# Bi-level routing attention block in raw Bass: ordering of the per-region output normalisation on the Vector engine

A Trainium2 kernel in raw Bass, reviewed for correctness before it was run.

## The reference

~~~python
import numpy as np
import jax
import jax.numpy as jnp
def _softmax(x, axis=-1):
    return jax.nn.softmax(x, axis=axis)
def _gelu(x):
    return jax.nn.gelu(x, approximate=True)
def _silu(x):
    return jax.nn.silu(x)
def _sigmoid(x):
    return jax.nn.sigmoid(x)
def _layernorm(x, axis=-1, eps=1e-05):
    m = jnp.mean(x, axis=axis, keepdims=True)
    v = jnp.var(x, axis=axis, keepdims=True)
    return (x - m) / jnp.sqrt(v + eps)
def _scatter_add(tgt, idx, src, axis=0):
    return tgt.at[idx].add(src)
def _segment_sum(src, seg, n):
    return jax.ops.segment_sum(src, seg, n)
kernel_name = 'mk_conv_preact_d1_conv_nhwc512_r2_c3d0ce'
def setup_inputs(seed: int=0):
    np.random.seed(seed)
    _w = jnp.asarray
    def _rec_inputs():
        import jax
        import jax.numpy as jnp
        _gk = jax.random.key(seed)
        x = -0.0003957 + 1 * jax.random.normal(jax.random.fold_in(_gk, 1), (8, 56, 56, 256), jnp.float32)
        return x
    x = _rec_inputs()
    def _L0_conv_setup():
        import jax, jax.numpy as jnp
        import numpy as np
        DIM = 256
        HEADS = 8
        HEAD_DIM = DIM // HEADS
        N_WIN = 7
        TOPK = 4
        SCALE = DIM ** (-0.5)
        def _grid2seq(t, rs):
            B, C, H, W = t.shape
            rh, rw = (H // rs[0], W // rs[1])
            t = t.reshape(B, HEADS, HEAD_DIM, rh, rs[0], rw, rs[1])
            t = t.transpose(0, 1, 3, 5, 4, 6, 2)
            return (t.reshape(B, HEADS, rh * rw, rs[0] * rs[1], HEAD_DIM), rh, rw)
        def _seq2grid(t, rh, rw, rs):
            B, m, nreg, _, d = t.shape
            t = t.reshape(B, m, rh, rw, rs[0], rs[1], d)
            t = t.transpose(0, 1, 6, 2, 4, 3, 5)
            return t.reshape(B, m * d, rh * rs[0], rw * rs[1])
        key = jax.random.key(seed)
        ks = jax.random.split(key, 7)
        B, H, W = (8, 56, 56)
        x = jax.random.normal(ks[0], (B, H, W, DIM), dtype=jnp.float32)
        qkv_w = jax.random.normal(ks[1], (3 * DIM, DIM), dtype=jnp.float32) * DIM ** (-0.5)
        qkv_b = jnp.zeros((3 * DIM,), dtype=jnp.float32)
        lepe_w = jax.random.normal(ks[2], (DIM, 1, 3, 3), dtype=jnp.float32) * 0.1
        lepe_b = jnp.zeros((DIM,), dtype=jnp.float32)
        out_w = jax.random.normal(ks[3], (DIM, DIM), dtype=jnp.float32) * DIM ** (-0.5)
        out_b = jnp.zeros((DIM,), dtype=jnp.float32)
        return {'x': x, 'qkv_w': qkv_w, 'qkv_b': qkv_b, 'lepe_w': lepe_w, 'lepe_b': lepe_b, 'out_w': out_w, 'out_b': out_b}
    _L0_conv_all = _L0_conv_setup()
    _L0_conv_in = {k: v for k, v in _L0_conv_all.items() if k in ('qkv_w', 'qkv_b', 'lepe_w', 'lepe_b', 'out_w', 'out_b')}
    del _L0_conv_all
    return {'x': x, 'L0_conv_qkv_w': _L0_conv_in['qkv_w'], 'L0_conv_qkv_b': _L0_conv_in['qkv_b'], 'L0_conv_lepe_w': _L0_conv_in['lepe_w'], 'L0_conv_lepe_b': _L0_conv_in['lepe_b'], 'L0_conv_out_w': _L0_conv_in['out_w'], 'L0_conv_out_b': _L0_conv_in['out_b']}
def reference(x, L0_conv_qkv_w, L0_conv_qkv_b, L0_conv_lepe_w, L0_conv_lepe_b, L0_conv_out_w, L0_conv_out_b):
    import jax
    import jax.numpy as jnp
    def _L0_conv_ref(x, qkv_w, qkv_b, lepe_w, lepe_b, out_w, out_b):
        import jax, jax.numpy as jnp
        import numpy as np
        DIM = 256
        HEADS = 8
        HEAD_DIM = DIM // HEADS
        N_WIN = 7
        TOPK = 4
        SCALE = DIM ** (-0.5)
        def _grid2seq(t, rs):
            B, C, H, W = t.shape
            rh, rw = (H // rs[0], W // rs[1])
            t = t.reshape(B, HEADS, HEAD_DIM, rh, rs[0], rw, rs[1])
            t = t.transpose(0, 1, 3, 5, 4, 6, 2)
            return (t.reshape(B, HEADS, rh * rw, rs[0] * rs[1], HEAD_DIM), rh, rw)
        def _seq2grid(t, rh, rw, rs):
            B, m, nreg, _, d = t.shape
            t = t.reshape(B, m, rh, rw, rs[0], rs[1], d)
            t = t.transpose(0, 1, 6, 2, 4, 3, 5)
            return t.reshape(B, m * d, rh * rs[0], rw * rs[1])
        xc = x.transpose(0, 3, 1, 2)
        N, C, H, W = xc.shape
        rs = (H // N_WIN, W // N_WIN)
        qkv = jnp.einsum('nchw,oc->nohw', xc, qkv_w) + qkv_b[None, :, None, None]
        q, k, v = jnp.split(qkv, 3, axis=1)
        def pool(t):
            t = t.reshape(N, C, N_WIN, rs[0], N_WIN, rs[1])
            return t.mean(axis=(3, 5))
        q_r = jax.lax.stop_gradient(pool(q)).transpose(0, 2, 3, 1).reshape(N, N_WIN * N_WIN, C)
        k_r = jax.lax.stop_gradient(pool(k)).reshape(N, C, N_WIN * N_WIN)
        a_r = q_r @ k_r
        _, idx_r = jax.lax.top_k(a_r, TOPK)
        idx_r = jnp.broadcast_to(idx_r[:, None], (N, HEADS, N_WIN * N_WIN, TOPK))
        qs, rh, rw = _grid2seq(q, rs)
        ks_, _, _ = _grid2seq(k, rs)
        vs, _, _ = _grid2seq(v, rs)
        bsz, nh, kv_nreg, kv_rsz, hd = ks_.shape
        q_nreg = qs.shape[2]
        idx = idx_r[:, :, :, :, None, None]
        key_g = jnp.take_along_axis(ks_[:, :, None], idx, axis=3)
        val_g = jnp.take_along_axis(vs[:, :, None], idx, axis=3)
        key_g = key_g.reshape(bsz, nh, q_nreg, TOPK * kv_rsz, hd)
        val_g = val_g.reshape(bsz, nh, q_nreg, TOPK * kv_rsz, hd)
        attn = jnp.einsum('bhnqd,bhnkd->bhnqk', qs * SCALE, key_g)
        attn = jax.nn.softmax(attn, axis=-1)
        out = jnp.einsum('bhnqk,bhnkd->bhnqd', attn, val_g)
        out = _seq2grid(out, rh, rw, rs)
        lepe = jax.lax.conv_general_dilated(v, lepe_w, window_strides=(1, 1), padding='SAME', feature_group_count=DIM, dimension_numbers=('NCHW', 'OIHW', 'NCHW'))
        lepe = lepe + lepe_b[None, :, None, None]
        out = out + lepe
        out = jnp.einsum('nchw,oc->nohw', out, out_w) + out_b[None, :, None, None]
        return out.transpose(0, 2, 3, 1)
    def _gn(v, G=32, eps=1e-05):
        B_, H_, W_, C_ = v.shape
        g = v.reshape(B_, H_, W_, G, C_ // G)
        m = jnp.mean(g, axis=(1, 2, 4), keepdims=True)
        s = jnp.var(g, axis=(1, 2, 4), keepdims=True)
        return ((g - m) / jnp.sqrt(s + eps)).reshape(v.shape)
    def _ln_c(v, eps=1e-06):
        m = jnp.mean(v, axis=-1, keepdims=True)
        s = jnp.var(v, axis=-1, keepdims=True)
        return (v - m) / jnp.sqrt(s + eps)
    def _ln_t(v, eps=1e-05):
        m = jnp.mean(v, axis=-1, keepdims=True)
        s = jnp.var(v, axis=-1, keepdims=True)
        return (v - m) / jnp.sqrt(s + eps)
    def _to_tokens(v):
        B_, H_, W_, C_ = v.shape
        return v.reshape(B_, H_ * W_, C_)
    def _from_tokens(t, like):
        return t.reshape(like.shape)
    x = x + _L0_conv_ref(_gn(x), L0_conv_qkv_w, L0_conv_qkv_b, L0_conv_lepe_w, L0_conv_lepe_b, L0_conv_out_w, L0_conv_out_b)
    return x
_drawn_inputs = setup_inputs
def setup_inputs(seed=0):
    import zlib
    import numpy as np
    out = dict(_drawn_inputs(seed))
    spreads = {'L0_conv_qkv_b': (0.0, 0.1), 'L0_conv_lepe_b': (0.0, 0.1), 'L0_conv_out_b': (0.0, 0.1)}
    factors = {}
    for name, (base, spread) in spreads.items():
        noise = np.random.default_rng([zlib.crc32(name.encode()), seed]).standard_normal(out[name].shape)
        drawn = base * np.exp(spread * noise) if base else spread * noise
        out[name] = jnp.asarray(drawn.astype(out[name].dtype))
    for name, factor in factors.items():
        out[name] = (out[name] * factor).astype(out[name].dtype)
    return out
~~~

## The kernel before

This version failed with a data race:

~~~text
RaceCondition: Single-core race (core 0)
WRITE(o_norm) without proper synchronization with prior op READ(o_norm) which is DVE instruction #112, but this WRITE is only synchronized with DVE instructions through #111.
Prior Instruction I-46061 : DVE TensorTensor wait:S[lepe_begun]>=7 out=[dt.float32@o_row_set:[[1792, 128], [56, 16], [1, 8]]] in=[dt.float32@o_norm_set:[[128, 128], [1, 128]], dt.float32@lepe_set:[[6272, 128], [3136, 2], [56, 8], [1, 8]]] op=AluOpType.add  update:S[o_row_done]++1
Current Instruction I-46069 : DVE TensorTensor wait:S[attn_done]>=2 out=[dt.float32@o_norm_set:[[128, 128], [1, 128]]] in=[dt.float32@bank6_set:[[512, 128], [1, 128]], dt.float32@recips_t_set:[[128, 128], [1, 128]]] op=AluOpType.mult  update:S[o_normed]++1
~~~

~~~python
from contextlib import ExitStack
import concourse.bass as bass
from concourse import mybir
F32 = mybir.dt.float32
U32 = mybir.dt.uint32
I32 = mybir.dt.int32
ALU = mybir.AluOpType
ACT = mybir.ActivationFunctionType
AX = mybir.AxisListType
P = 128
NB, H, W, C = 8, 56, 56, 256
HEADS, HD = 8, 32
NWIN, TOPK = 7, 4
RS = H // NWIN
RT = RS * RS
NREG = NWIN * NWIN
ROW = RS * W
TOK = H * W
KC = C // P
HG = P // HD
KEYS = TOPK * RT
CH = KEYS // P
TT = 2 * W
NT = ROW // TT
PADW = W + 2
GROUP = C // 32
EPS = 1e-5
SCALE = C ** -0.5
TAPS = 9
EARLY_TAPS = 3
LATE = KC * (TAPS - EARLY_TAPS)
X_TILES = KC * NWIN
X_AHEAD = 8
IN_A = 6
LAST = NWIN - 1
STEPS = (1, 1, 0, 1, 1, 1, 1)
STEPS_OF_LAST = (1, 1, 1, 0, 1, 1, 1)
IDX_BITS = 6
BY_DMA = (0, 1, 3)
BY_POOL = 2
SLOTS = 3
K_SLOTS = 2
ALL = NB * NREG
ROWS = NB * NWIN
def attention_kernel(nc, x, w_qkv, w_out, b_qkv, b_out, w_tap, b_tap, ident_d, group_d, out):
    x_rows = x.rearrange("g (j p) c -> g p j c", p=TT)
    out_rows = out.rearrange("g (j p) c -> g p j c", p=TT)
    x_img = x.rearrange("(b r) (j p) c -> b p (r j) c", b=NB, p=TT)
    with ExitStack() as ctx:
        def sb(name, shape, dt=F32):
            return ctx.enter_context(nc.sbuf_tensor(name, shape, dt))
        def sem(name):
            return ctx.enter_context(nc.semaphore(name))
        wqkv = sb("wqkv", [P, KC, 3 * C])
        wout = sb("wout", [P, KC, C])
        bqkv = sb("bqkv", [P, 3 * KC])
        bq_scaled = sb("bq_scaled", [P, KC])
        bout = sb("bout", [TT, C])
        taps = sb("taps", [P, KC, TAPS])
        btap = sb("btap", [P, KC])
        ident = sb("ident", [P, P])
        group = sb("group", [P, P])
        x_tok = sb("x_tok", [P, NWIN * NT * C])
        x_in = x_tok[0:TT, :].rearrange("p (t c) -> p t c", c=C)
        v_pad = x_tok[:, 0:KC * PADW * PADW].rearrange("p (k r c) -> p k r c", k=KC, r=PADW)
        xn = sb("xn", [P, KC, TOK])
        k_all = sb("k_all", [P, KC, TOK])
        v_tok = sb("v_tok", [RT, NREG, C])
        lepe = sb("lepe", [P, KC, TOK])
        q_row = sb("q_row", [P, 2, KC, NWIN, RT])
        o_row = sb("o_row", [P, 2, KC, ROW])
        resid = sb("resid", [TT, 2, NT, C])
        probs = sb("probs", [P, HG, KEYS])
        v_row = probs[:, :, :].rearrange("p a b -> p (a b)")[:, 0:KC * ROW].rearrange("p (k t) -> p k t", k=KC)
        o_norm = sb("o_norm", [P, P])
        recips = sb("recips", [P, HG, HD])
        recips_t = sb("recips_t", [P, P])
        probs_t = sb("probs_t", [P, 2, 2, 2 * CH * P])
        k_sel = sb("k_sel", [P, K_SLOTS, KC, KEYS])
        v_sel = sb("v_sel", [P, SLOTS, CH, C])
        tap_products = [probs_t[:, 0, :, 0:ROW], o_row[:, 0, :, :]]
        neg_max = sb("neg_max", [P, 2, HG])
        denom = sb("denom", [P, 2, HG])
        rdenom = sb("rdenom", [P, 2, HG])
        stats = sb("stats", [P, KC, NWIN, 6])
        mv = sb("mv", [P, KC, 2])
        dev = sb("dev", [P, KC])
        var2 = sb("var2", [P, KC])
        rstd = sb("rstd", [P, KC])
        neg_half = sb("neg_half", [P, KC])
        shift = sb("shift", [P, KC])
        x_sum = probs_t[:, 1, 0, 0:KC * NREG].rearrange("p (k r) -> p k r", k=KC)
        qk_mean = probs_t[:, 1, 0, 128:128 + 2 * KC * NREG].rearrange("p (m r) -> p m r", m=2 * KC)
        affinity = probs_t[0:NREG, 1, 0, 384:384 + NREG]
        top = sb("top", [NREG, 8])
        top_idx = sb("top_idx", [NREG, 8], U32)
        packed_idx = sb("packed_idx", [NREG, TOPK], I32)
        idx_row = sb("idx_row", [1, NREG], I32)
        s_bank = ctx.enter_context(nc.psum_tensor("s_bank", [P, HG, 512], F32))
        bank = [s_bank[:, i, :] for i in range(HG)]
        bank += [ctx.enter_context(nc.psum_tensor(f"bank{i}", [P, 512], F32)) for i in range(HG, 8)]
        weights_in, x_in_done, idx_in = sem("weights_in"), sem("x_in_done"), sem("idx_in")
        v_sel_done, k_sel_done = sem("v_sel_done"), sem("k_sel_done")
        v_sel_in = [sem(f"v_sel_in{i}") for i in range(SLOTS)]
        resid_in = [sem(f"resid_in{i}") for i in range(2)]
        out_stored = [sem(f"out_stored{i}") for i in range(2)]
        resid_ready = sem("resid_ready")
        dve_self = sem("dve_self")
        setup_done, zeros_done = sem("setup_done"), sem("zeros_done")
        x_turned, x_evac, stats_done, mean_done, mean_taken, var_done = map(
            sem, ("x_turned", "x_evac", "stats_done", "mean_done", "mean_taken", "var_done"))
        var_ready, scale_ready, row_normed, region_sums = map(
            sem, ("var_ready", "scale_ready", "row_normed", "region_sums"))
        var_eps, rstd_ready = sem("var_eps"), sem("rstd_ready")
        v_proj, k_proj, v_evac, k_evac, v_turned, v_tok_evac, pad_clear, pad_evac = map(
            sem, ("v_proj", "k_proj", "v_evac", "k_evac", "v_turned", "v_tok_evac", "pad_clear", "pad_evac"))
        means_proj, means_evac, affinity_done, top_done, lepe_done = map(
            sem, ("means_proj", "means_evac", "affinity_done", "top_done", "lepe_done"))
        v_tok_evac_dve = sem("v_tok_evac_dve")
        taps_done, taps_added, lepe_begun, lepe_step = map(
            sem, ("taps_done", "taps_added", "lepe_begun", "lepe_step"))
        q_proj, q_evac_act, q_evac_dve = sem("q_proj"), sem("q_evac_act"), sem("q_evac_dve")
        scores_done, max_done, exp_done, inv_done, o_normed = map(
            sem, ("scores_done", "max_done", "exp_done", "inv_done", "o_normed"))
        recips_done, recips_turned, recips_evac = map(sem, ("recips_done", "recips_turned", "recips_evac"))
        probs_turned, probs_t_evac, attn_done, o_row_done, out_proj, out_evac = map(
            sem, ("probs_turned", "probs_t_evac", "attn_done", "o_row_done", "out_proj", "out_evac"))
        def by_region(flat):
            return flat.rearrange("p (g r c) -> p r g c", g=NWIN, r=RS)
        def by_image(flat):
            return flat.rearrange("p (r g c) -> p r g c", r=RS, g=NWIN)
        def lepe_row(k, rr):
            return lepe[:, k, rr * ROW:(rr + 1) * ROW].rearrange("p (r c) -> p r c", c=W)
        def tap_input(t, k, rr):
            return v_pad[:, k, rr * RS + t // 3:rr * RS + t // 3 + RS, t % 3:t % 3 + W]
        N_WEIGHTS = 8
        def chosen(eng, r):
            word = eng.value_load(idx_row[0:1, r % NREG:r % NREG + 1])
            return [nc.s_assert_within((word >> (IDX_BITS * j)) & (2 ** IDX_BITS - 1), 0, NREG - 1,
                                       skip_runtime_bounds_check_because="max_index gives one of the 49 regions")
                    for j in range(TOPK)]
        block = ctx.enter_context(nc.Block())
        @block.sync
        def _(sp):
            sp.dma_start(x_in, x_img[0]).then_inc(x_in_done, 16)
            sp.dma_start(ident[:], ident_d).then_inc(weights_in, 16)
            sp.dma_start(group[:], group_d).then_inc(weights_in, 16)
            sp.dma_start(wqkv[:], w_qkv.rearrange("(k p) o -> p k o", p=P)).then_inc(weights_in, 16)
            sp.dma_start(bqkv[:], b_qkv).then_inc(weights_in, 16)
            sp.dma_start(taps[:], w_tap).then_inc(weights_in, 16)
            sp.dma_start(btap[:], b_tap).then_inc(weights_in, 16)
            sp.dma_start(wout[:], w_out.rearrange("(k p) o -> p k o", p=P)).then_inc(weights_in, 16)
            sp.dma_start(bout[:], b_out).then_inc(weights_in, 16)
            def store_row(g):
                sp.wait_ge(out_evac, 2 * g + 2)
                sp.dma_start(out_rows[g], resid[:, g % 2, :, :]).then_inc(out_stored[g % 2], 16)
            def load_resid(g):
                if g >= 2:
                    sp.wait_ge(out_stored[g % 2], 16 * (g // 2))
                sp.dma_start(resid[:, g % 2, :, :], x_rows[g]).then_inc(resid_in[g % 2], 16)
            def select_values(r):
                reg = chosen(sp, r)
                if r >= SLOTS:
                    sp.wait_ge(attn_done, r - SLOTS + 1)
                for j in BY_DMA:
                    half = RT * (j % 2)
                    sp.dma_start(v_sel[half:half + RT, r % SLOTS, j // 2, :],
                                 v_tok[:, bass.ds(reg[j], 1), :]).then_inc(v_sel_in[r % SLOTS], 16)
            for b in range(NB):
                sp.wait_ge(top_done, b + 1)
                if b:
                    sp.wait_ge(attn_done, b * NREG)
                    sp.wait_ge(k_sel_done, b * NREG)
                    sp.wait_ge(v_sel_done, b * NREG)
                sp.dma_start(idx_row[:], packed_idx[:, 0:1]).then_inc(idx_in, 16)
                sp.wait_ge(idx_in, 16 * (b + 1))
                sp.wait_ge(v_tok_evac, 2 * NWIN * (b + 1))
                sp.wait_ge(v_tok_evac_dve, 2 * NWIN * (b + 1))
                for rr in range(NWIN):
                    g = b * NWIN + rr
                    for rc in range(NWIN):
                        select_values(g * NWIN + rc)
                        if rc == 1:
                            load_resid(g)
                        if rc == 6 and rr:
                            store_row(g - 1)
                        if rc == 3 and rr == LAST and b + 1 < NB:
                            sp.wait_ge(lepe_done, NWIN * (b + 1))
                            sp.dma_start(x_in, x_img[b + 1]).then_inc(x_in_done, 16)
                store_row(b * NWIN + LAST)
            for i in range(2):
                sp.wait_ge(out_stored[i], 16 * (ROWS // 2))
        @block.gpsimd
        def _(pool):
            pool.memset(neg_half[:], -0.5).then_inc(zeros_done, 1)
            def add_bias(g):
                pool.wait_ge(resid_in[g % 2], 16 * (g // 2 + 1))
                pool.tensor_tensor(resid[:, g % 2, :, :], resid[:, g % 2, :, :],
                                   bout[:, :].unsqueeze(1).to_broadcast([TT, NT, C]),
                                   ALU.add).then_inc(resid_ready, 1)
            def gather_keys(r, reg):
                if r >= K_SLOTS:
                    pool.wait_ge(scores_done, 2 * (r - K_SLOTS + 1))
                for j in range(TOPK):
                    last = pool.tensor_copy(k_sel[:, r % K_SLOTS, :, RT * j:RT * (j + 1)],
                                            k_all[:, :, bass.ds(reg[j] * RT, RT)])
                last.then_inc(k_sel_done, 1)
            def gather_values(r, reg):
                if r >= SLOTS:
                    pool.wait_ge(attn_done, r - SLOTS + 1)
                pool.tensor_copy(v_sel[0:RT, r % SLOTS, 1, :],
                                 v_tok[:, bass.ds(reg[BY_POOL], 1), :].rearrange("p n c -> p (n c)")
                                 ).then_inc(v_sel_done, 1)
            def multiply_taps(g, rr):
                pool.wait_ge(pad_evac, g + (1 if rr == LAST else 2))
                if g:
                    pool.wait_ge(lepe_begun, g)
                for t, k in ((2, 0), (2, 1), (1, 1)):
                    last = pool.tensor_tensor(tap_products[t - 1][:, k, :].rearrange("p (r c) -> p r c", c=W),
                                              tap_input(t, k, rr),
                                              taps[:, k, t:t + 1].unsqueeze(2).to_broadcast([P, RS, W]), ALU.mult)
                last.then_inc(taps_added, 1)
            def add_taps(g, rr):
                row = lepe[:, :, rr * ROW:(rr + 1) * ROW]
                pool.wait_ge(taps_done, g + 1)
                pool.wait_ge(taps_added, 2 * g + 1)
                pool.tensor_tensor(row, row, tap_products[0], ALU.add).then_inc(taps_added, 1)
                pool.wait_ge(taps_added, 2 * (g + 1))
                pool.tensor_tensor(row, row, tap_products[1], ALU.add).then_inc(lepe_begun, 1)
            pool.wait_ge(weights_in, 16 * N_WEIGHTS)
            pool.wait_ge(zeros_done, 1)
            for b in range(NB):
                pool.wait_ge(var_eps, b + 1)
                pool.tensor_tensor(rstd[:], var2[:], neg_half[:], ALU.pow).then_inc(rstd_ready, 1)
                pool.wait_ge(x_turned, X_TILES * (b + 1))
                pool.memset(v_pad[:, :, 0:PADW:PADW - 1, :], 0.0).then_inc(pad_clear, 1)
                pool.memset(v_pad[:, :, 1:PADW - 1, 0:PADW:PADW - 1], 0.0).then_inc(pad_clear, 1)
                pool.wait_ge(pad_clear, 2 * (b + 1))
                for rr in range(LAST):
                    multiply_taps(b * NWIN + rr, rr)
                    add_taps(b * NWIN + rr, rr)
                multiply_taps(b * NWIN + LAST, LAST)
                pool.wait_ge(idx_in, 16 * (b + 1))
                pool.wait_ge(k_evac, X_TILES * (b + 1))
                first = b * NREG
                reg = {}
                for r in range(first, first + K_SLOTS):
                    reg[r] = chosen(pool, r)
                    gather_keys(r, reg[r])
                add_taps(b * NWIN + LAST, LAST)
                pool.wait_ge(v_tok_evac, 2 * NWIN * (b + 1))
                pool.wait_ge(v_tok_evac_dve, 2 * NWIN * (b + 1))
                gather_values(first, reg[first])
                for r in range(first, first + NREG):
                    end = first + NREG
                    if r + 1 < end:
                        gather_values(r + 1, reg[r + 1])
                    if r + K_SLOTS < end:
                        reg[r + K_SLOTS] = chosen(pool, r + K_SLOTS)
                        gather_keys(r + K_SLOTS, reg[r + K_SLOTS])
                    if r % NWIN == LAST:
                        add_bias(r // NWIN)
        @block.scalar
        def _(act):
            act.wait_ge(weights_in, 16 * N_WEIGHTS)
            act.wait_ge(setup_done, 1)
            def normalize(rr):
                for k in range(KC):
                    act.activation(xn[:, k, rr * ROW:(rr + 1) * ROW], xn[:, k, rr * ROW:(rr + 1) * ROW], ACT.Identity,
                                   bias=shift[:, k:k + 1], scale=rstd[:, k:k + 1]).then_inc(row_normed, 1)
            def multiply_taps(g, rr):
                act.wait_ge(pad_evac, g + (1 if rr == LAST else 2))
                if g:
                    act.wait_ge(lepe_begun, g)
                for k in range(KC):
                    act.activation(lepe_row(k, rr), tap_input(0, k, rr), ACT.Identity,
                                   bias=btap[:, k:k + 1], scale=taps[:, k, 0:1])
                act.activation(tap_products[0][:, 0, :].rearrange("p (r c) -> p r c", c=W),
                               tap_input(1, 0, rr), ACT.Copy, scale=taps[:, 0, 1:2]).then_inc(taps_done, 1)
            def qkv_row(b, rr):
                g = b * NWIN + rr
                if g:
                    act.wait_ge(v_turned, 4 * g)
                for k in range(KC):
                    act.wait_ge(v_proj, KC * g + k + 1)
                    act.activation(by_region(v_row[:, k, :]), by_image(bank[2 + k][:, 0:ROW]), ACT.Identity,
                                   bias=bqkv[:, 2 * KC + k:2 * KC + k + 1]).then_inc(v_evac, 1)
                    ins = act.activation(v_pad[:, k, rr * RS + 1:rr * RS + 1 + RS, 1:1 + W],
                                         bank[2 + k][:, 0:ROW].rearrange("p (r c) -> p r c", c=W), ACT.Identity,
                                         bias=bqkv[:, 2 * KC + k:2 * KC + k + 1])
                ins.then_inc(pad_evac, 1)
                if rr < LAST:
                    normalize(rr + 1)
                for k in range(KC):
                    act.wait_ge(k_proj, KC * g + k + 1)
                    act.activation(by_region(k_all[:, k, rr * ROW:(rr + 1) * ROW]), by_image(bank[k][:, 0:ROW]),
                                   ACT.Identity, bias=bqkv[:, KC + k:KC + k + 1]).then_inc(k_evac, 1)
                if rr:
                    multiply_taps(g - 1, rr - 1)
                for m in (2, 3):
                    act.wait_ge(v_turned, 4 * g + m + 1)
                    n = min(2, NWIN - 2 * m)
                    act.copy(v_tok[:, rr * NWIN + 2 * m:rr * NWIN + 2 * m + n, :],
                             bank[4 + m][0:RT, 0:n * C].rearrange("p (n c) -> p n c", n=n)).then_inc(v_tok_evac, 1)
            def q_evac(g):
                act.wait_ge(q_proj, KC * g + 1)
                act.activation(q_row[:, g % 2, 0, :, :].rearrange("p g (r c) -> p r g c", r=RS),
                               by_image(bank[7][:, 0:ROW]), ACT.Identity,
                               bias=bq_scaled[:, 0:1], scale=SCALE).then_inc(q_evac_act, 1)
            def exp(r, u):
                act.wait_ge(max_done, 2 * r + u // 2 + 1)
                if r:
                    act.wait_ge(probs_turned, 2 * (r - 1) + u // 2 + 1)
                if r >= 2:
                    act.wait_ge(inv_done, r - 1)
                act.activation(probs[:, u, :], bank[u][:, 0:KEYS], ACT.Exp, bias=neg_max[:, r % 2, u:u + 1],
                               accum_out=denom[:, r % 2, u:u + 1]).then_inc(exp_done, 1)
            def probs_t_out(r, hf):
                act.wait_ge(probs_turned, 2 * r + hf + 1)
                if r % NREG == 0 and hf == 0:
                    act.wait_ge(lepe_begun, NWIN * (r // NREG + 1))
                if r >= 2 and hf == 0:
                    act.wait_ge(attn_done, r - 1)
                act.copy(probs_t[:, r % 2, hf, :], bank[4 + hf][:, :]).then_inc(probs_t_evac, 1)
            def recips_out(r):
                act.wait_ge(recips_turned, r + 1)
                act.copy(recips_t[:], bank[6][:, P:2 * P]).then_inc(recips_evac, 1)
            def x_out(b):
                for n in range(X_TILES):
                    t, k = divmod(n, KC)
                    act.wait_ge(x_turned, X_TILES * b + n + 1)
                    act.copy(xn[:, k, ROW * t:ROW * (t + 1)], bank[n % 4][:, 0:ROW]).then_inc(x_evac, 1)
            x_out(0)
            for b in range(NB):
                act.wait_ge(scale_ready, b + 1)
                act.wait_ge(pad_clear, 2 * (b + 1))
                normalize(0)
                for rr in range(NWIN):
                    qkv_row(b, rr)
                act.wait_ge(means_proj, b + 1)
                for m in range(2 * KC):
                    act.activation(qk_mean[:, m, :], bank[0][:, NREG * m:NREG * (m + 1)], ACT.Identity,
                                   bias=bqkv[:, m:m + 1], scale=1.0 / RT).then_inc(means_evac, 1)
                multiply_taps(b * NWIN + LAST, LAST)
                q_evac(b * NWIN)
                first, end = b * NREG, (b + 1) * NREG
                for u in range(HG):
                    exp(first, u)
                for r in range(first, end):
                    g, rc = divmod(r, NWIN)
                    if rc == 2 and g % NWIN < LAST:
                        q_evac(g + 1)
                    probs_t_out(r, 0)
                    if r + 1 < end:
                        exp(r + 1, 0)
                        exp(r + 1, 1)
                    probs_t_out(r, 1)
                    recips_out(r)
                    if r + 1 < end:
                        exp(r + 1, 2)
                        exp(r + 1, 3)
                if b + 1 < NB:
                    x_out(b + 1)
        @block.vector
        def _(dve):
            own = [0]
            def settle(ins):
                own[0] += 1
                ins.then_inc(dve_self, 1)
                dve.wait_ge(dve_self, own[0])
            dve.wait_ge(weights_in, 16 * N_WEIGHTS)
            dve.tensor_scalar(bq_scaled[:], bqkv[:, 0:KC], SCALE, None, ALU.mult).then_inc(setup_done, 1)
            lepe_count = [0]
            lepe_at = {}
            def late_taps(b, rr, start, stop):
                for i in range(start, stop):
                    t, k = EARLY_TAPS + i // KC, i % KC
                    if i == 0:
                        dve.wait_ge(lepe_begun, b * NWIN + rr + 1)
                    if i >= KC:
                        dve.wait_ge(lepe_step, lepe_at[b, rr, k])
                    ins = dve.scalar_tensor_tensor(lepe_row(k, rr), tap_input(t, k, rr), taps[:, k, t:t + 1],
                                                   lepe_row(k, rr), ALU.mult, ALU.add)
                    if i == LATE - 1:
                        ins.then_inc(lepe_done, 1)
                    else:
                        lepe_count[0] += 1
                        lepe_at[b, rr, k] = lepe_count[0]
                        ins.then_inc(lepe_step, 1)
            def v_tok_out(b, rr):
                for m in range(2):
                    dve.wait_ge(v_turned, 4 * (b * NWIN + rr) + m + 1)
                    dve.tensor_copy(v_tok[:, rr * NWIN + 2 * m:rr * NWIN + 2 * m + 2, :],
                                    bank[4 + m][0:RT, :].rearrange("p (n c) -> p n c", n=2)).then_inc(v_tok_evac_dve, 1)
            def sums_row(b, rr):
                dve.wait_ge(row_normed, KC * (b * NWIN + rr + 1))
                for k in range(KC):
                    ins = dve.tensor_reduce(
                        x_sum[:, k, rr * NWIN:(rr + 1) * NWIN],
                        xn[:, k, rr * ROW:(rr + 1) * ROW].rearrange("p (r g c) -> p g r c", r=RS, g=NWIN), AX.XY, ALU.add)
                ins.then_inc(region_sums, 1)
            def q_evac(g):
                dve.wait_ge(q_proj, KC * g + 2)
                dve.tensor_scalar(q_row[:, g % 2, 1, :, :].rearrange("p g (r c) -> p r g c", r=RS),
                                  by_image(bank[7][:, 0:ROW]), SCALE,
                                  bq_scaled[:, 1:2], ALU.mult, ALU.add).then_inc(q_evac_dve, 1)
            def out_half(g, m):
                if m == 0:
                    dve.wait_ge(resid_ready, g + 1)
                dve.wait_ge(out_proj, 2 * g + m + 1)
                dve.tensor_tensor(resid[:, g % 2, 2 * m:2 * m + 2, :],
                                  bank[7][0:TT, :].rearrange("p (j c) -> p j c", j=2),
                                  resid[:, g % 2, 2 * m:2 * m + 2, :], ALU.add).then_inc(out_evac, 1)
            def maximum(r, hf):
                dve.wait_ge(scores_done, 2 * r + hf + 1)
                dve.tensor_reduce(neg_max[:, r % 2, 2 * hf:2 * hf + 2], s_bank[:, 2 * hf:2 * hf + 2, 0:KEYS],
                                  AX.X, ALU.max, negate=True).then_inc(max_done, 1)
            def invert(r):
                dve.wait_ge(exp_done, HG * (r + 1))
                dve.reciprocal(rdenom[:, r % 2, :], denom[:, r % 2, :]).then_inc(inv_done, 1)
            def spread(r):
                dve.wait_ge(inv_done, r + 1)
                if r:
                    dve.wait_ge(recips_turned, r)
                dve.tensor_copy(recips[:], rdenom[:, r % 2, :].unsqueeze(2).to_broadcast([P, HG, HD])
                                ).then_inc(recips_done, 1)
            def normalize_o(r):
                dve.wait_ge(attn_done, r + 1)
                dve.tensor_tensor(o_norm[:], bank[6][:, 0:P], recips_t[:], ALU.mult).then_inc(o_normed, 1)
            def take_region(r):
                g, rc = divmod(r, NWIN)
                rr = g % NWIN
                dve.wait_ge(o_normed, r + 1)
                if r % NREG == 0:
                    dve.wait_ge(lepe_begun, NWIN * (r // NREG + 1))
                cols = slice(RS * rc, RS * (rc + 1))
                dve.tensor_tensor(o_row[:, g % 2, :, :].rearrange("p k (r c) -> p k r c", c=W)[:, :, :, cols],
                                  o_norm[:].rearrange("p (k r c) -> p k r c", k=KC, r=RS),
                                  lepe[:, :, rr * ROW:(rr + 1) * ROW].rearrange("p k (r c) -> p k r c", c=W)[:, :, :, cols],
                                  ALU.add).then_inc(o_row_done, 1)
            def x_stats(b, tiles):
                for n in tiles:
                    t, k = divmod(n, KC)
                    dve.wait_ge(x_evac, X_TILES * b + n + 1)
                    ins = dve.bn_stats(stats[:, k, t, :], xn[:, k, ROW * t:ROW * (t + 1)])
                    if n == X_TILES - 1:
                        ins.then_inc(stats_done, 1)
            def beside(b, rr, rc):
                if rr < LAST - 1:
                    late_taps(b, rr + 1, IN_A + sum(STEPS[:rc]), IN_A + sum(STEPS[:rc + 1]))
                if rr == 1:
                    late_taps(b, LAST, sum(STEPS_OF_LAST[:rc]), sum(STEPS_OF_LAST[:rc + 1]))
                if rr == LAST - 1:
                    late_taps(b, LAST, IN_A + sum(STEPS[:rc]), IN_A + sum(STEPS[:rc + 1]))
            def image(b):
                dve.wait_ge(stats_done, b + 1)
                for k in range(KC):
                    last = dve.bn_aggr(mv[:, k, :], stats[:, k, :, :])
                last.then_inc(mean_done, 1)
                dve.wait_ge(mean_taken, b + 1)
                settle(dve.tensor_tensor(dev[:], mv[:, :, 0], bank[4][:, 0:KC], ALU.subtract))
                settle(dve.tensor_tensor(dev[:], dev[:], dev[:], ALU.mult))
                dve.tensor_tensor(var2[:], dev[:], mv[:, :, 1], ALU.add).then_inc(var_done, 1)
                dve.wait_ge(var_ready, b + 1)
                dve.tensor_scalar(var2[:], bank[5][:, 0:KC], EPS, None, ALU.add).then_inc(var_eps, 1)
                dve.wait_ge(rstd_ready, b + 1)
                dve.scalar_tensor_tensor(shift[:], bank[4][:, 0:KC], -1.0, rstd[:], ALU.mult,
                                         ALU.mult).then_inc(scale_ready, 1)
                sums_row(b, 0)
                sums_row(b, 1)
                v_tok_out(b, 0)
                sums_row(b, 2)
                v_tok_out(b, 1)
                late_taps(b, 0, 0, LATE)
                for rr in range(2, LAST):
                    sums_row(b, rr + 1)
                    v_tok_out(b, rr)
                    late_taps(b, rr - 1, 0, IN_A)
                v_tok_out(b, LAST)
                dve.wait_ge(affinity_done, b + 1)
                settle(dve.tensor_copy(affinity, bank[6][0:NREG, 0:NREG]))
                settle(dve.max(top[:], affinity))
                settle(dve.max_index(top_idx[:], top[:], affinity))
                word = top_idx[:, TOPK - 1:TOPK]
                for j in range(TOPK - 2, -1, -1):
                    ins = dve.scalar_tensor_tensor(packed_idx[:, j:j + 1], word, float(2 ** IDX_BITS),
                                                   top_idx[:, j:j + 1], ALU.mult, ALU.add)
                    word = packed_idx[:, j:j + 1]
                    if j:
                        settle(ins)
                    else:
                        ins.then_inc(top_done, 1)
                late_taps(b, LAST - 1, 0, IN_A)
                q_evac(b * NWIN)
                first, end = b * NREG, (b + 1) * NREG
                maximum(first, 0)
                maximum(first, 1)
                for r in range(first, end):
                    g, rc = divmod(r, NWIN)
                    rr = g % NWIN
                    if r + 1 < end:
                        maximum(r + 1, 0)
                    invert(r)
                    if r > first:
                        normalize_o(r - 1)
                    if rr < LAST and rc == 5:
                        q_evac(g + 1)
                    spread(r)
                    if r + 1 < end:
                        maximum(r + 1, 1)
                    if r > first:
                        take_region(r - 1)
                    if rr and rc in (2, 3):
                        out_half(g - 1, rc - 2)
                    beside(b, rr, rc)
                if b + 1 < NB:
                    x_stats(b + 1, range(X_AHEAD))
                normalize_o(end - 1)
                take_region(end - 1)
                if b + 1 < NB:
                    x_stats(b + 1, range(X_AHEAD, X_TILES))
                for m in range(2):
                    out_half(b * NWIN + LAST, m)
            x_stats(0, range(X_TILES))
            for b in range(NB):
                image(b)
        @block.tensor
        def _(pe):
            pe.wait_ge(weights_in, 16 * N_WEIGHTS)
            def project(dst, col, rr, done):
                for k in range(KC):
                    last = pe.matmul(dst[:, 0:ROW], wqkv[:, k, col:col + P], xn[:, k, rr * ROW:(rr + 1) * ROW],
                                     start=(k == 0), stop=(k == KC - 1))
                last.then_inc(done, 1)
            def project_q(g, k, part):
                rr = g % NWIN
                if part == 0:
                    if k:
                        pe.wait_ge(q_evac_act, g + 1)
                        if rr > 1:
                            pe.wait_ge(out_evac, 2 * (g - 1))
                    elif g:
                        pe.wait_ge(q_evac_dve, g)
                        if rr == 0:
                            pe.wait_ge(out_evac, 2 * g)
                ins = pe.matmul(bank[7][:, 0:ROW], wqkv[:, part, P * k:P * (k + 1)],
                                xn[:, part, rr * ROW:(rr + 1) * ROW], start=(part == 0), stop=(part == KC - 1))
                if part == KC - 1:
                    ins.then_inc(q_proj, 1)
            def project_out(g, j):
                if j == 0:
                    pe.wait_ge(o_row_done, NWIN * (g + 1))
                    if g % NWIN < LAST - 1:
                        pe.wait_ge(q_evac_act, g + 3)
                    elif g % NWIN == LAST - 1:
                        pe.wait_ge(q_evac_dve, g + 2)
                    else:
                        pe.wait_ge(out_evac, 2 * g)
                elif j == 2:
                    pe.wait_ge(out_evac, 2 * g + 1)
                for k in range(KC):
                    ins = pe.matmul(bank[7][0:TT, C * (j % 2):C * (j % 2 + 1)],
                                    o_row[:, g % 2, k, TT * j:TT * (j + 1)], wout[:, k, :],
                                    start=(k == 0), stop=(k == KC - 1))
                if j % 2:
                    ins.then_inc(out_proj, 1)
            def scores(r, hf):
                g, rc = divmod(r, NWIN)
                if hf == 0:
                    pe.wait_ge(k_sel_done, r + 1)
                    if rc == 0:
                        pe.wait_ge(q_evac_act, g + 1)
                        pe.wait_ge(q_evac_dve, g + 1)
                if r:
                    pe.wait_ge(exp_done, HG * (r - 1) + 2 * hf + 2)
                for u in (2 * hf, 2 * hf + 1):
                    s = slice(HD * u, HD * (u + 1))
                    for k in range(KC):
                        last = pe.matmul(bank[u][RT * k:RT * (k + 1), 0:KEYS], q_row[s, g % 2, k, rc, :],
                                         k_sel[s, r % K_SLOTS, k, :], start=True, stop=True)
                last.then_inc(scores_done, 1)
            def turn_probs(r, hf):
                if r:
                    pe.wait_ge(probs_t_evac, 2 * (r - 1) + hf + 1)
                for u in (2 * hf, 2 * hf + 1):
                    pe.wait_ge(exp_done, HG * r + u + 1)
                    for c in range(CH):
                        at = P * (CH * (u % 2) + c)
                        t = pe.transpose(bank[4 + hf][:, at:at + P], probs[:, u, P * c:P * (c + 1)], ident[:])
                t.then_inc(probs_turned, 1)
            def attend(r):
                pe.wait_ge(v_sel_in[r % SLOTS], 16 * len(BY_DMA) * (r // SLOTS + 1))
                pe.wait_ge(v_sel_done, r + 1)
                pe.wait_ge(recips_evac, r + 1)
                if r:
                    pe.wait_ge(o_normed, r)
                pe.wait_ge(probs_t_evac, 2 * r + 2)
                for k in range(KC):
                    for c in range(CH):
                        for u in range(HG):
                            head = HG * k + u
                            at = P * (CH * (u % 2) + c) + RT * k
                            last = pe.matmul(bank[6][HD * u:HD * (u + 1), RT * k:RT * (k + 1)],
                                             v_sel[:, r % SLOTS, c, HD * head:HD * (head + 1)],
                                             probs_t[:, r % 2, u // 2, at:at + RT],
                                             start=(c == 0), stop=(c == CH - 1))
                last.then_inc(attn_done, 1)
            def turn_recips(r):
                pe.wait_ge(recips_done, r + 1)
                if r:
                    pe.wait_ge(o_normed, r)
                pe.transpose(bank[6][:, P:2 * P], recips[:].rearrange("p u d -> p (u d)"),
                             ident[:]).then_inc(recips_turned, 1)
            def turn_x(b, tiles):
                for n in tiles:
                    t, k = divmod(n, KC)
                    if n == 0:
                        pe.wait_ge(x_in_done, 16 * (b + 1))
                    if n >= 4:
                        pe.wait_ge(x_evac, X_TILES * b + n - 3)
                    elif b and n == 0:
                        pe.wait_ge(exp_done, HG * b * NREG)
                    for j in range(NT):
                        last = pe.transpose(bank[n % 4][:, TT * j:TT * (j + 1)],
                                            x_in[:, NT * t + j, P * k:P * (k + 1)], ident[0:TT, 0:TT])
                    last.then_inc(x_turned, 1)
            def image(b):
                pe.wait_ge(mean_done, b + 1)
                if b:
                    pe.wait_ge(probs_t_evac, 2 * b * NREG)
                pe.matmul(bank[4][:, 0:KC], group[:], mv[:, :, 0], start=True, stop=True).then_inc(mean_taken, 1)
                pe.wait_ge(var_done, b + 1)
                pe.matmul(bank[5][:, 0:KC], group[:], var2[:], start=True, stop=True).then_inc(var_ready, 1)
                pe.wait_ge(scale_ready, b + 1)
                pe.wait_ge(x_evac, X_TILES * (b + 1))
                for rr in range(NWIN):
                    g = b * NWIN + rr
                    pe.wait_ge(row_normed, KC * (g + 1))
                    if g:
                        pe.wait_ge(pad_evac, g)
                    for k in range(KC):
                        project(bank[2 + k], 2 * C + P * k, rr, v_proj)
                    if g:
                        pe.wait_ge(k_evac, KC * g)
                    for k in range(KC):
                        project(bank[k], C + P * k, rr, k_proj)
                    pe.wait_ge(v_evac, KC * (g + 1))
                    if g:
                        pe.wait_ge(v_tok_evac, 2 * g)
                        pe.wait_ge(v_tok_evac_dve, 2 * g)
                    if b and rr == 0:
                        pe.wait_ge(out_evac, 2 * g)
                    for reg in range(NWIN):
                        for k in range(KC):
                            at = C * (reg % 2) + P * k
                            last = pe.transpose(bank[4 + reg // 2][0:RT, at:at + P],
                                                v_row[:, k, RT * reg:RT * (reg + 1)], ident[:])
                        if reg % 2 or reg == LAST:
                            last.then_inc(v_turned, 1)
                pe.wait_ge(region_sums, NWIN * (b + 1))
                pe.wait_ge(k_evac, X_TILES * (b + 1))
                for m in range(2 * KC):
                    for k in range(KC):
                        last = pe.matmul(bank[0][:, NREG * m:NREG * (m + 1)], wqkv[:, k, P * m:P * (m + 1)],
                                         x_sum[:, k, :], start=(k == 0), stop=(k == KC - 1))
                last.then_inc(means_proj, 1)
                pe.wait_ge(v_tok_evac, 2 * NWIN * (b + 1))
                pe.wait_ge(v_tok_evac_dve, 2 * NWIN * (b + 1))
                for part in range(KC):
                    project_q(b * NWIN, 0, part)
                pe.wait_ge(means_evac, 2 * KC * (b + 1))
                for k in range(KC):
                    last = pe.matmul(bank[6][0:NREG, 0:NREG], qk_mean[:, k, :], qk_mean[:, KC + k, :],
                                     start=(k == 0), stop=(k == KC - 1))
                last.then_inc(affinity_done, 1)
                for part in range(KC):
                    project_q(b * NWIN, 1, part)
                first, end = b * NREG, (b + 1) * NREG
                pe.wait_ge(top_done, b + 1)
                scores(first, 0)
                scores(first, 1)
                for r in range(first, end):
                    g, rc = divmod(r, NWIN)
                    rr = g % NWIN
                    if rr < LAST and rc in (0, 5):
                        project_q(g + 1, rc // 5, 0)
                    if rr and rc == 3:
                        project_out(g - 1, 1)
                    if r + 1 < end:
                        scores(r + 1, 0)
                    turn_probs(r, 0)
                    if r > first:
                        attend(r - 1)
                    if rr and rc == 3:
                        project_out(g - 1, 2)
                    if rr < LAST and rc == 5:
                        project_q(g + 1, 1, 1)
                    if r + 1 < end:
                        scores(r + 1, 1)
                    turn_probs(r, 1)
                    if rr and rc in (2, 3):
                        project_out(g - 1, 3 * (rc - 2))
                    turn_recips(r)
                    if rr < LAST and rc == 0:
                        project_q(g + 1, 0, 1)
                if b + 1 < NB:
                    turn_x(b + 1, range(X_AHEAD))
                attend(end - 1)
                if b + 1 < NB:
                    turn_x(b + 1, range(X_AHEAD, X_TILES))
                for j in range(NT):
                    project_out(b * NWIN + LAST, j)
            turn_x(0, range(X_TILES))
            for b in range(NB):
                image(b)
def kernel(x, L0_conv_qkv_w, L0_conv_qkv_b, L0_conv_lepe_w, L0_conv_lepe_b, L0_conv_out_w, L0_conv_out_b):
    import numpy as np
    import concourse.bacc as bacc
    from concourse.bass_utils import run_bass_kernel_spmd as run
    def chunked(a):
        a = np.asarray(a)
        return np.ascontiguousarray(np.moveaxis(a.reshape(-1, P, *a.shape[1:]), 0, 1))
    arrays = {
        "x": np.ascontiguousarray(np.asarray(x).reshape(NB * NWIN, ROW, C)),
        "w_qkv": np.ascontiguousarray(np.asarray(L0_conv_qkv_w).T),
        "w_out": np.ascontiguousarray(np.asarray(L0_conv_out_w).T),
        "b_qkv": chunked(L0_conv_qkv_b),
        "b_out": np.ascontiguousarray(np.broadcast_to(np.asarray(L0_conv_out_b), (TT, C))),
        "w_tap": chunked(np.asarray(L0_conv_lepe_w).reshape(C, TAPS)),
        "b_tap": chunked(L0_conv_lepe_b),
        "ident": np.eye(P, dtype=np.float32),
        "group": np.kron(np.eye(P // GROUP), np.full((GROUP, GROUP), 1.0 / GROUP)).astype(np.float32),
    }
    nc = bacc.Bacc("TRN2", target_bir_lowering=False, num_devices=1)
    args = [nc.dram_tensor(f"{n}_dram", list(a.shape), F32, kind="ExternalInput").ap() for n, a in arrays.items()]
    out = nc.dram_tensor("out_dram", [NB * NWIN, ROW, C], F32, kind="ExternalOutput").ap()
    attention_kernel(nc, *args, out)
    r = run(nc, [{f"{n}_dram": a for n, a in arrays.items()}], core_ids=[0])
    return r.results[0]["out_dram"].reshape(NB, H, W, C)
~~~

## The change

The kernel runs group norm, QKV projection, top-4 region routing, gathered attention, a 3x3 depthwise conv and the output projection over eight images, with hand-placed semaphores between all engines. `o_norm` is a single buffer that `normalize_o` fills for each region and `take_region` drains into `o_row`. The change makes `normalize_o(r)` wait until `take_region(r-1)` has completed, using the existing `o_row_done` count, so that the buffer is rewritten only after it has been read.

~~~diff
--- before.py
+++ after.py
@@ -424,8 +424,10 @@
                     dve.wait_ge(recips_turned, r)
                 dve.tensor_copy(recips[:], rdenom[:, r % 2, :].unsqueeze(2).to_broadcast([P, HG, HD])
                                 ).then_inc(recips_done, 1)
             def normalize_o(r):
+                if r:
+                    dve.wait_ge(o_row_done, r)
                 dve.wait_ge(attn_done, r + 1)
                 dve.tensor_tensor(o_norm[:], bank[6][:, 0:P], recips_t[:], ALU.mult).then_inc(o_normed, 1)
             def take_region(r):
                 g, rc = divmod(r, NWIN)
~~~

## The check

The check is the build for the chip, then a run in the instruction-level simulator with its race detector on. The run must end, and the outputs must be finite and agree with the reference within bounds. The ways it can end:

A. it passes
B. a data race: two accesses to the same memory (SBUF, PSUM or DRAM) that nothing orders, a PSUM bank conflict among them
C. a semaphore race: a wait that different increments can meet, or an increment or clear that is not ordered with a wait and can change what the wait sees
D. deadlock or hang: instructions wait on each other for ever, whether the build finds the cycle, the simulator stops, or the run times out
E. NaN or inf turns up in an output or on the way
F. wrong values: finite, but they differ from the reference by more than the check allows
G. a read of memory that was never written or still holds another tile's data, or an access out of bounds
H. the build refuses the kernel: no space, an operand or instruction that the hardware rules do not allow, or a check of the builder such as low-precision accumulation
I. the chip stops the program with an error

## The review, before the run

**The changed wait.** `take_region` is the only incrementer of `o_row_done`, once per region in order, so the count is r once `take_region(r-1)` completes. `dve.wait_ge(o_row_done, r)` therefore covers exactly the read that was reported: #112 was the read, and the old sync reached only #111. Vector program order puts `take_region(r-1)` before `normalize_o(r)`, in the loop and at the tail, so the wait cannot block for ever. At an image edge `normalize_o(49)` needs 49, and `take_region(48)` supplied it.

The old run stopped at region 1 of image 0, so later code is unproven. The detector demands a wait or an explicit drain even within the Vector engine. This agrees with the Trainium skill's VectorE page, which says the DRAIN does not make same-engine dependences safe.

**Other Vector-to-Vector hazards**
- `rdenom`: `invert(r)` overwrites what `spread(r-2)` read. `spread(r-1)` waited `recips_turned` >= r-1, which implies `spread(r-2)` finished. Safe.
- `recips`: `recips_turned` >= r. Safe.
- `neg_max`: `scores_done` implies the exps of r-1, which come after those of r-2. Safe.
- `lepe`: late taps chain on `lepe_step`. Each row's last tap precedes `normalize_o` of that row, and `take_region` waits `o_normed`, which covers it. `STEPS` and `STEPS_OF_LAST` each sum to 6, and 6 + `IN_A` = 12 = `LATE`.
- `o_row`: `out_half(g-2, 1)` waited on `out_proj` before row g writes the same parity. `lepe_begun` >= 7(b+1) covers its use as `tap_products[1]`.
- `stats`, `mv`, `dev`, `var2`: ordered by `stats_done`, the `settle` waits and the mean and variance handshakes.

**Bank 6.** `turn_recips(r)` waits `o_normed` >= r. `attend(r)` waits `recips_evac` >= r+1 and `o_normed` >= r. ACT and Vector reads are therefore never concurrent with each other or with PE writes.

**Bank 7, first used by the output projection after row 0**
- q(g+1, k=0) waits `q_evac_dve` >= g+1.
- `project_out(g-1, 0)` waits `q_evac_act` >= g+2, or `q_evac_dve` >= g+1 in the last row.
- j=2 waits the first half's `out_evac`.
- q(g+1, k=1) waits `q_evac_act` >= g+2, plus `out_evac` >= 2g once rr >= 1.
- The two parts of a q group sit in iterations rc 0 and 5, and output projections in rc 2 and 3, so groups do not interleave.

**Deadlock.** `out_half(g-1, 0)` at rc 2 needs `project_out(g-1, 1)`, which opens PE's rc 3. PE needs only `spread(r)` to get there, and Vector has already issued it. At the tail, the first eight x tiles need ACT past `recips_out(end-1)`, which PE has already fed.

**Image turnover**
- `x_in` overwrites `v_pad` after `lepe_done` >= 7(b+1), which implies the Pool and ACT tap reads too.
- Pool's write to `o_row[:, 0]` follows `pad_evac`, which follows PE's `project_out` of the previous last row.
- `probs`/`v_row` is covered by `probs_turned`.
- `probs_t` as `x_sum`, `qk_mean` and `affinity` is covered by `attn_done` and `top_done`, including odd images, where region 49 lands in parity 1.
- Banks 4 to 7 are covered by `probs_t_evac`, `scale_ready` and `out_evac`.

**DMA buffers.** The `resid` load for g waits for g//2 stores of its parity, a count of 16*(g//2). `v_sel` slots wait `attn_done` >= r-2, and three DMAs give 48 per use. The final wait of 16*28 per parity matches 56 rows.

**Numerics.** All tensors are fp32 except the index tensors `top_idx`, `packed_idx` and `idx_row`. The packed index stays below 2^24. Heads, regions and taps map consistently, and the change alters no value.

**Least trusted.** `idx_row` is rewritten at image 1 over reads made by SP's own `value_load`. The order runs through `v_sel_in`, `attend` and `attn_done` >= 49b. It holds if a DMA's completion carries SP's earlier register loads. Pool's loads are covered directly by `k_sel_done`.

Chances: A 0.76, B 0.12, C 0.02, D 0.03, E 0.01, F 0.03, G 0.01, H 0.01, I 0.01

Forecast: A.

## The result

The version passed the check. It also gave the right result on a Trainium2 chip.

## Why

**The repaired place.** The failed run's two instructions can be placed by their wait values. The prior one reads `o_norm` and waits `S[lepe_begun]>=7`; among the `take_region` calls only `take_region(0)` has that wait. The current one waits `S[attn_done]>=2`, which is `normalize_o(1)`. The conflict was a write to `o_norm` over a read not shown to be finished, both on the Vector engine.

The old order fell short by exactly one instruction. In trip r = 1 the loop issues `maximum(2, 1)` and then `take_region(0)`. Before `normalize_o(1)`, `invert(2)` waits `exp_done` >= 12. The exps of region 2 with u = 2 and 3 waited `max_done` >= 6, which is `maximum(2, 1)`. That matches "only synchronized with DVE instructions through #111", with the read at #112.

The added `dve.wait_ge(o_row_done, r)` closes this gap. `take_region` is the only writer of that count and adds one per region, so r means `take_region(r-1)` has completed. The index runs over all images, so `normalize_o(49)` needs 49 and `take_region(48)` supplies it.

The wait sits inside the function, so the tail call `normalize_o(end - 1)` gets it too. A wait for r-1 would have left the same gap. A wait for r+1 would have blocked Vector on its own later `take_region(r)`. Neither was run.

**No new cycle.** Vector runs in order, and `take_region(r-1)` stands before `normalize_o(r)` in the loop and at the tail. The added wait asks only for an instruction already issued.

**Reciprocals and bank 6.** `turn_recips(r)` waits `o_normed` >= r, so neither its own write to columns 128 to 255 of bank 6 nor the write to `recips_t` by `recips_out(r)`, which follows it, can run while `normalize_o(r-1)` reads. `attend(r)` waits `recips_evac` >= r+1, so `normalize_o(r)` finds the right `recips_t`.

**Accumulation flags in bank 6.** `attend` keeps four groups open at once across the `u` loop, each with `start=(c == 0)`. They write partitions `HD * u` to `HD * (u + 1)`, one 32-partition quadrant each. The Trainium skill's "PSUM — Partial Sum Buffer" page states that a starting matmul clears bits per bank and quadrant, so the groups do not disturb each other. On the chip, two groups open at once in one quadrant, each with its own start, would have lost partial sums without any error.

**Late taps before `take_region`.** No Vector instruction waits on `lepe_done`. The last taps are ordered through `dve.wait_ge(o_normed, r + 1)`, because `normalize_o` stands after them in program order. `STEPS` and `STEPS_OF_LAST` each sum to 6, and 6 + `IN_A` = `LATE` = 12, so every tap is issued before its row is taken. A row's last step moved past its first `normalize_o` would break this (not run).

**Bank 7.** `project_q` waits `q_evac_dve` for k = 0 and `q_evac_act` for k = 1, and `out_evac` as well where an output projection came between. `project_out` at j = 0 waits `q_evac_act`, `q_evac_dve` or, in an image's last row, `out_evac`, and its j = 2 waits the first half's `out_evac`. Each new use of the bank by these two, the first of an image apart, therefore waits until the previous contents have been read; that first use follows the V transposes and stands behind PE's wait on `v_tok_evac`.

**What is not settled.** The pass covers all eight images but does not show which other waits are needed, since none was removed. Whether the old version would have given wrong values on the chip is not shown either.

## On a chip

A simulator pass shows the order that semaphores enforce, but not by itself how the chip's overlapping engines time their accesses, and the "PSUM — Partial Sum Buffer" page of the Trainium skill says a bank collision there brings wrong data and an error status. Here the result on a Trainium2 chip was also right, which closes the question for that run only. No chip run of the earlier version is shown.

## The review in hindsight

The forecast was right. The deciding step was to match the added count to the reported read: "the count is r once `take_region(r-1)` completes", joined with the observation that Vector program order already puts that instruction first. Since the old run had stopped at region 1, it also mattered that the review went on to the later rows and to image turnover.

One flaw is real. The review said the VectorE page shows that the DRAIN "does not make same-engine dependences safe". That page of the Trainium skill, "VectorE: DVE Perf Modes", states this for a read after a write, whereas the reported hazard was a write after a read. The tool message alone was enough to show that the detector wants proper synchronization there.

The place given least trust, `idx_row`, was left on a condition: "It holds if a DMA's completion carries SP's earlier register loads". The check raised no fault there.

The review also did not spell out the four accumulation groups that `attend` keeps open in bank 6, which the quadrant layout makes safe.

## What to carry to other kernels

When a race report says a write is synchronized only through instruction n-1, find which wait reaches n-1, and then look for a count that the missing instruction itself raises. Check that this count has a single producer, that its value at every trip including tails and outer-loop edges is exactly the one waited for, and, where producer and waiter share an engine, that the producer stands earlier in its queue. A single buffer written by one Vector instruction and read by another, as `o_norm` is here, needs a wait or an explicit drain between them in the race detector even though the engine issues in sequence. After a fix to an early failure, review the later trips afresh, because the failed run says nothing about them.
